# A change to a kernel

A Trainium2 kernel in raw Bass. Each change is traced through the code before it is run; then its result is given, and at the end why.

## The inputs

From the reference program:

~~~python
kernel_name = 'mk_perceiver_d1_seqx_r4_b5f8c8'
~~~

The reference program's inputs, by name, type and shape:

~~~text
x: float32 [64, 32, 256]
ctx_768: float32 [64, 257, 192]
L0_xattn_Wq: float32 [256, 256]
L0_xattn_bq: float32 [256]
L0_xattn_Wk: float32 [192, 256]
L0_xattn_bk: float32 [256]
L0_xattn_Wv: float32 [192, 256]
L0_xattn_bv: float32 [256]
L0_xattn_Wo: float32 [256, 256]
L0_xattn_bo: float32 [256]
L0_attn_W: float32 [256, 256]
L0_attn_proj: float32 [256]
L0_attn_concat_w: float32 [256, 512]
L0_attn_concat_b: float32 [256]
L0_ffn_Wg: float32 [8, 256]
L0_ffn_W1: float32 [8, 1024, 256]
L0_ffn_b1: float32 [8, 1024]
L0_ffn_Wo: float32 [256, 512]
L0_ffn_bo: float32 [256]
~~~

## The kernel

This version passes the check below. Parts that the changes do not touch are left out, as marked.

~~~python
from contextlib import ExitStack
import numpy as np
import concourse.bass as bass
from concourse import mybir
ALU = mybir.AluOpType
ACT = mybir.ActivationFunctionType
AX = mybir.AxisListType
F32 = mybir.dt.float32
F32R = mybir.dt.float32r
F16 = mybir.dt.float16
I32 = mybir.dt.int32
T, NQ, C, CK, NK = 64, 32, 256, 192, 257
NKP = 258
NT = T * NQ
NTILE = NT // 128
CLAMP = 10000.0
EPS = 1e-5
NEG = float(np.finfo(np.float32).min)
E, HF = 8, 512
NPAIR = T // 2
CH = 2
NS = 39
BASE = 16512
KB = 1024
C_ID = 0
C_GM = 128
C_OM = 132
C_R = 136
C_MN = 168
C_M01 = 232
C_IOTA = 234
C_U = 242
C_I128 = 370
C_ONE = 498
C_PE = 626
C_TH = 627
C_TOK = 643
C_END = 659
# ... lines 39 to 56 left out
def build(nc, d, out, vx_d, y_d, g_d):
    ctx = ExitStack()
    with ctx:
        def sem(name):
            return ctx.enter_context(nc.semaphore(name))
        B = [ctx.enter_context(nc.psum_tensor(f"bank{i}", [128, 512], F32)) for i in range(8)]
        top = [0]
        def area(start, end):
            top[0] = [BASE + int(start * KB), BASE + int(end * KB)]
        def put(name, shape, dt=F32):
            size = 2 if dt == F16 else 4
            for n in shape[1:]:
                size *= n
            size = -(-size // 32) * 32
            at, end = top[0]
            assert at + size <= end, (name, at + size - end)
            top[0][0] += size
            return nc.alloc_sbuf_tensor_at(name, shape, dt, offset=at)
# ... lines 75 to 96 left out
        OT = put("OT", [128, 2, NT])
# ... lines 98 to 112 left out
        s_t0 = sem("s_t0")
        s_t0e = sem("s_t0e")
        s_q = sem("s_q")
        s_qe = sem("s_qe")
        s_bd = sem("s_bd")
        s_wh = sem("s_wh")
        s_wl = sem("s_wl")
        s_cx = [sem("s_cx0"), sem("s_cx1")]
        s_hi = sem("s_hi")
        s_lo = sem("s_lo")
        s_vx = sem("s_vx")
        s_vxe = sem("s_vxe")
        s_vz = sem("s_vz")
        s_vd = sem("s_vd")
        s_vc = sem("s_vc")
        s_vb = [sem("s_vb0"), sem("s_vb1")]
        s_v1 = sem("s_v1")
        s_base = sem("s_base")
        s_basee = sem("s_basee")
        s_xbb = sem("s_xbb")
        s_ws = sem("s_ws")
        s_wsh = sem("s_wsh")
        s_wsd = sem("s_wsd")
        s_k = sem("s_k")
        s_v = sem("s_v")
        s_s = sem("s_s")
        s_t = sem("s_t")
        s_tt = sem("s_tt")
        s_o = sem("s_o")
        s_ot = sem("s_ot")
        s_cl = sem("s_cl")
        s_nm = sem("s_nm")
        s_pte = [sem("s_pte0"), sem("s_pte1")]
        s_kl = sem("s_kl")
        s_ttl = sem("s_ttl")
        s_vz2 = sem("s_vz2")
        s_qb = sem("s_qb")
        s_qbl = sem("s_qbl")
        s_pz = sem("s_pz")
        s_cm = sem("s_cm")
        s_rc = sem("s_rc")
        s_rm = sem("s_rm")
        s_m = sem("s_m")
        s_ke = sem("s_ke")
        s_pe = sem("s_pe")
        s_ve = sem("s_ve")
        s_tte = sem("s_tte")
        s_ex = sem("s_ex")
        s_pt = sem("s_pt")
        s_ote = sem("s_ote")
        area(27, 107)
        qh = put("qh", [128, 4, T, NQ])
        ql = put("ql", [128, 2, T, NQ])
        QH = put("QH", [128, 2, 4, 128], F32R)
        QL = put("QL", [128, 2, 2, 128], F32R)
        xnT = put("xnT", [128, 2, 512])
        qT = put("qT", [128, 2, 512])
        wA = put("wA", [128, 2, 2 * C])
        wH = put("wH", [128, 2, 2 * C], F32R)
        wL = put("wL", [128, 2, 2 * C], F32R)
        Wq = put("Wq", [128, 2, C])
        base = put("base", [128, C])
        c256 = put("c256", [128, 2, T])
        area(22.5, 27)
        lA = put("lA", [128, 2, 2, NKP], F32R)
        area(137, 139)
        Mb = put("Mb", [128, 2, C])
        area(139, 207.75)
        cx = put("cx", [128, 2, 2, 2, NKP])
        hA = put("hA", [128, 2, 2, 2, NKP], F32R)
        vx = put("vx", [T, 2, 4, 65], F32R)
        Vs = put("Vs", [128, 3, 2, 4, 65])
        Vw = put("Vw", [128, 2, CH, 260])
        Vbd = put("Vbd", [96, 2, CH, 260], F32R)
        KS = put("KS", [128, 2, 4, NKP], F32R)
        Sc = put("Sc", [128, 2, 4, NK])
        Pm = put("Pm", [128, 2, 4, NK])
        PT = put("PT", [128, 2, 2, 4, 128])
        mx = put("mx", [128, 2, 4])
        nm = put("nm", [128, 2, 4])
        Pt = put("Pt", [128, 2, 96])
        PTt = put("PTt", [96, 2, 128], F32R)
        rc = put("rc", [128, 2, 4])
        rm = put("rm", [128, 2, 4, 4])
        xa = xb
        cf = cst
        gm = cf[:, C_GM:C_GM + 4]
        om = cf[:, C_OM:C_OM + 4]
        pP = [B[2], B[3]]
        pT = [B[4], B[5]]
        pO = [B[6], B[7]]
        NST = 16
        def whalves(n):
            if n == 0:
                return [WaR[:, w, :, :].rearrange("p k n -> p (k n)") for w in range(2)]
            return [WcR[:, w, n - 1, :] for w in range(2)]
        with nc.Block() as block:
            @block.sync
            def _(sp):
                for g in range(4):
                    sp.dma_start(xa[:, 4 * g:4 * g + 4, :],
                                 d["x"].rearrange("(n a) b c -> (a b) n c", a=4)[:, 4 * g:4 * g + 4, :]
                                 ).then_inc(s_x[g], 16)
                sp.dma_start(cst[:, :], d["cst"]).then_inc(s_c, 16)
                sp.dma_start(Wq[:, :, :], d["Wq"].rearrange("(k p) n -> p k n", p=128)).then_inc(s_c, 16)
                sp.dma_start(bcol[:, :], d["bcol"]).then_inc(s_c, 16)
                for i, w in enumerate(("Wk", "Wv")):
                    o = i * C
                    sp.dma_start(wA[:, 0, o:o + C], d[w][0:128, :]).then_inc(s_w, 16)
                    sp.dma_start(wA[0:64, 1, o:o + C], d[w][128:192, :]).then_inc(s_w, 16)
                    sp.dma_start(wA[64:128, 1, o:o + C], d[w][128:192, :]).then_inc(s_w, 16)
                sp.dma_start(c256[:, 0, :], d["c256"][0:128, :]).then_inc(s_w, 16)
                sp.dma_start(c256[0:64, 1, :], d["c256"][128:192, :]).then_inc(s_w, 16)
                sp.dma_start(Wo[:, :, :], d["xWo"].rearrange("(k p) n -> p k n", p=128)).then_inc(s_w, 16)
                sp.dma_start(bcc[:, :, :], bcast(d["brow"], 128)).then_inc(s_w, 16)
                def load_ctx(j):
                    if j >= 2:
                        sp.wait_ge(s_lo, 2 * (j - 1))
                    s = s_cx[j % 2]
                    src = d["ctxT"]
                    sp.dma_start(cx[:, j % 2, 0, :, :], src[2 * j:2 * j + 2, 0:128, :].rearrange("b p n -> p b n")).then_inc(s, 16)
                    for h in range(2):
                        sp.dma_start(cx[64 * h:64 * h + 64, j % 2, 1, :, :],
                                     src[2 * j:2 * j + 2, 128:192, :].rearrange("b p n -> p b n")).then_inc(s, 16)
                load_ctx(0)
                load_ctx(1)
                sp.wait_ge(s_vz, 1)
                sp.dma_start(vx_d.rearrange("w g t c -> (w g t c)").rearrange("(p n) -> p n", p=128),
                             Vw[:, :, :, :].rearrange("p a b c -> p (a b c)")).then_inc(s_vz2, 16)
                sp.wait_ge(s_vz2, 16)
                sp.wait_ge(s_vxe, 2)
                sp.wait_ge(s_v1, 3)
                for w in range(2):
                    sp.dma_start(bass.AP(tensor=vx_d.tensor, offset=w * 4 * T * 260,
                                         ap=[[260, T], [T * 260 + 65, 4], [1, 65]]), vx[:, w, :, :].bitcast(F32)).then_inc(s_vd, 16)
                sp.wait_ge(s_vd, 32)
                def load_vb(c):
                    if c >= 2:
                        sp.wait_ge(s_vc, c - 1)
                    for n, w in enumerate((0, 1, 0)):
                        sp.dma_start(Vw[32 * n:32 * n + 4, c % 2, :, :], vx_d[w, :, CH * c:CH * c + CH, :]
                                     ).then_inc(s_vb[c % 2], 16)
                load_vb(0)
                load_vb(1)
                xbd = d["x"].rearrange("t (n b) c -> b t n c", b=2)
                for j in range(2, NPAIR):
                    load_ctx(j)
                    load_vb(j)
                    if j == 3:
                        sp.wait_ge(s_wl, 1)
                        sp.dma_start(wA[:, 0, :].rearrange("p (k n) -> p k n", k=2),
                                     d["aW"].rearrange("(k p) n -> p k n", p=128)).then_inc(s_w2, 16)
                        sp.dma_start(wA[:, 1, :], d["cwT"][0:128].rearrange("p k n -> p (k n)")).then_inc(s_w2, 16)
                        sp.dma_start(WgT[:, :, :], d["WgT"].rearrange("(k p) n -> p k n", p=128)).then_inc(s_w2, 16)
                    if j == 10:
                        sp.wait_ge(s_wsd, 4)
                        sp.dma_start(wA[:, 0, :], d["cwT"][128:256].rearrange("p k n -> p (k n)")).then_inc(s_ws, 16)
                    if j == 22:
                        sp.wait_ge(s_t0, 8)
                        sp.dma_start(xb[0:64, :, :], xbd[0]).then_inc(s_xb, 16)
                        sp.dma_start(xb[64:128, :, :], xbd[1]).then_inc(s_xb, 16)
            @block.gpsimd
            def _(g):
                g.memset(epw[:, 0, :], EPS).then_inc(s_ep, 1)
                g.memset(epw[:, 1, :], -0.5).then_inc(s_ep, 1)
                g.memset(Vw[:, :, :, :], 0.0).then_inc(s_vz, 1)
                g.memset(Vs[:, :, :, :, 64:65], 1.0).then_inc(s_v1, 1)
                g.memset(vx[:, 0, :, 64:65].bitcast(F32), 1.0).then_inc(s_v1, 1)
                g.memset(vx[:, 1, :, 64:65].bitcast(F32), 0.0).then_inc(s_v1, 1)
                g.memset(Pt[:, :, :], 0.0).then_inc(s_pz, 1)
                def rstd(c):
                    k = slice(4 * c, 4 * c + 4)
                    g.wait_ge(s_mv, 4 * c + 4)
                    if c == 0:
                        g.wait_ge(s_ep, 2)
                    g.tensor_tensor(rs[:, k], mv[:, k, 1], epw[:, 0, k], ALU.add).then_inc(s_ep, 1)
                    g.wait_ge(s_ep, 3 + c)
                    g.tensor_tensor(rs[:, k], rs[:, k], epw[:, 1, k], ALU.pow).then_inc(s_rs, 1)
                    g.wait_ge(s_rs, c + 1)
                def wlow(n, h):
                    g.wait_ge(s_wsh, n + 1)
                    hi, lo = whalves(n)
                    c = slice(256 * h, 256 * h + 256)
                    g.tensor_tensor(lo[:, c], wA[:, n % 2, c], hi[:, c].bitcast(F32), ALU.subtract).then_inc(s_wsd, 1)
                    g.wait_ge(s_wsd, 2 * n + h + 1)
                rstd(0)
                def split(j, n):
                    b = j % 2
                    if n == 0:
                        g.wait_ge(s_cx[b], 48 * (j // 2 + 1))
                        if j >= 2:
                            g.wait_ge(s_v, 2 * (j - 1))
                    if n < 2:
                        g.tensor_scalar(hA[:, b, n, :, :], cx[:, b, n, :, :], 1.0, None, ALU.mult).then_inc(s_hi, 1)
                    elif n == 2:
                        g.wait_ge(s_hi, 2 * j + 2)
                        g.tensor_tensor(lA[:, b, :, :], cx[:, b, 0, :, :], hA[:, b, 0, :, :].bitcast(F32), ALU.subtract
                                        ).then_inc(s_lo, 1)
                    else:
                        g.wait_ge(s_lo, 2 * j + 1)
                        g.tensor_tensor(hA[64:128, b, 1, :, :], cx[64:128, b, 1, :, :],
                                        hA[64:128, b, 1, :, :].bitcast(F32), ALU.subtract).then_inc(s_lo, 1)
                        g.wait_ge(s_lo, 2 * j + 2)
                def spread(i):
                    if i % 16 == 0:
                        g.wait_ge(s_bd, 12 * (i // 16 + 1))
                    if i >= 2:
                        g.wait_ge(s_s, 4 * (i - 1))
                    g.tensor_tensor(QH[:, i % 2, :, :].rearrange("p g (h q) -> p g h q", h=4),
                                    qh[:, :, i, :].unsqueeze(2).broadcast_to([128, 4, 4, NQ]),
                                    gm.unsqueeze(1).unsqueeze(3).broadcast_to([128, 4, 4, NQ]), ALU.mult
                                    ).then_inc(s_qb, 1)
                    g.tensor_tensor(QL[:, i % 2, :, :].rearrange("p g (h q) -> p g h q", h=4),
                                    ql[:, :, i, :].unsqueeze(2).broadcast_to([128, 2, 4, NQ]),
                                    gm.unsqueeze(1).unsqueeze(3).broadcast_to([128, 2, 4, NQ]), ALU.mult
                                    ).then_inc(s_qb, 1)
                for j in range(2):
                    for n in range(4):
                        split(j, n)
                for i in range(T):
                    if i == 0:
                        spread(0)
                        g.wait_ge(s_pz, 1)
                    if i + 1 < T:
                        spread(i + 1)
                    j, n = (i + 3) // 2 if i % 2 else (i + 2) // 2, 0 if i % 2 else 2
                    go = 2 <= j < NPAIR
                    if go:
                        split(j, n)
                    g.wait_ge(s_ex, 4 * i + 4)
                    if i >= 2:
                        g.wait_ge(s_tt, i - 1)
                    g.tensor_copy(Pt[:, i % 2, :].rearrange("p (w g) -> p w g", w=3)[:, :, 0:4],
                                  Pm[:, i % 2, :, NK - 1].unsqueeze(1).broadcast_to([128, 3, 4])).then_inc(s_pt, 1)
                    if i % 16 == 2 and i < 48:
                        rstd(i // 16 + 1)
                    if i in (10, 12, 14, 16, 30, 32):
                        m = (10, 12, 14, 16, 30, 32).index(i)
                        wlow(m // 2, m % 2)
                    if i == 47:
                        g.wait_ge(s_xb, 32)
                        g.wait_ge(s_basee, 1)
                    if 47 <= i < 47 + NTILE:
                        m = i - 47
                        g.tensor_tensor(xb[:, m, :], xb[:, m, :], base[:, :], ALU.add).then_inc(s_xbb, 1)
                        g.wait_ge(s_xbb, m + 1)
                    if go:
                        g.wait_ge(s_pt, i + 1)
                        split(j, n + 1)
            @block.vector
            def _(v):
                def stats(c):
                    v.wait_ge(s_x[c], 16)
                    for n in range(4 * c, 4 * c + 4):
                        v.bn_stats(st[:, n, :], xa[:, n, :]).then_inc(s_st, 1)
                    for n in range(4 * c, 4 * c + 4):
                        v.wait_ge(s_st, n + 1)
                        v.bn_aggr(mv[:, n, :], st[:, n, :]).then_inc(s_mv, 1)
                def xnorm(c):
                    v.wait_ge(s_mv, 4 * c + 4)
                    v.wait_ge(s_rs, c + 1)
                    for n in range(4 * c, 4 * c + 4):
                        v.tensor_scalar(xa[:, n, :], xa[:, n, :], mv[:, n, 0:1], rs[:, n:n + 1],
                                        ALU.subtract, ALU.mult).then_inc(s_xn, 1)
                def qevac(c):
                    for m in range(2):
                        v.wait_ge(s_q, 2 * c + m + 1)
                        if c:
                            v.wait_ge(s_bd, 12 * c)
                        v.tensor_scalar(qT[:, m, :], pT[m][:, :], bcol[:, m:m + 1], 0.25, ALU.add, ALU.mult
                                        ).then_inc(s_qe, 1)
                def qsplit(c, n):
                    m, n = n // 6, n % 6
                    k = slice(16 * c, 16 * c + 16)
                    gg = n % 2
                    r = slice(64 * gg, 64 * gg + 64)
                    o = slice(64 * (1 - gg), 128 - 64 * gg)
                    src = qT[r, m, :].rearrange("p (t b) -> p t b", b=NQ)
                    v.wait_ge(s_qe, 2 * c + m + 1)
                    if n < 2:
                        v.tensor_copy(qh[r, 2 * m + gg, k, :].bitcast(F32R), src).then_inc(s_bd, 1)
                    elif n < 4:
                        v.tensor_copy(qh[o, 2 * m + gg, k, :].bitcast(F32R), src).then_inc(s_bd, 1)
                    else:
                        v.wait_ge(s_bd, 12 * c + 6 * m + gg + 1)
                        v.tensor_tensor(ql[r, m, k, :], src, qh[r, 2 * m + gg, k, :], ALU.subtract).then_inc(s_bd, 1)
                stats(0)
                v.wait_ge(s_w, 16 * 10)
                v.wait_ge(s_c, 48)
                v.tensor_copy(wH[:, :, :], wA[:, :, :]).then_inc(s_wh, 1)
                v.wait_ge(s_wh, 1)
                v.tensor_tensor(wL[:, :, :], wA[:, :, :], wH[:, :, :].bitcast(F32), ALU.subtract).then_inc(s_wl, 1)
                xnorm(0)
                v.wait_ge(s_vx, 1)
                vs = B[6][0:T, 0:C].rearrange("p (g c) -> p g c", g=4)
                v.tensor_copy(vx[:, 0, :, 0:64], vs).then_inc(s_vxe, 1)
                v.wait_ge(s_vxe, 1)
                v.tensor_tensor(vx[:, 1, :, 0:64], vs, vx[:, 0, :, 0:64].bitcast(F32), ALU.subtract).then_inc(s_vxe, 1)
                v.wait_ge(s_base, 1)
                v.tensor_tensor(base[:, :], B[7][:, 0:C], bcc[:, 0, :], ALU.add).then_inc(s_basee, 1)
                qevac(0)
                for n in range(12):
                    qsplit(0, n)
                def clip(i, g):
                    v.wait_ge(s_s, 4 * i + g + 1)
                    v.tensor_scalar(Sc[:, i % 2, g, :], B[g % 2][:, 0:NK], -CLAMP, -CLAMP, ALU.max, ALU.max,
                                    accum_out=mx[:, i % 2, g:g + 1]).then_inc(s_cl, 1)
                def negmax(i, p):
                    v.wait_ge(s_cl, 4 * i + 2 * p + 2)
                    sc = Sc[:, i % 2, 2 * p:2 * p + 2, :].rearrange("p a b -> p (a b)")
                    v.tensor_scalar(sc, sc, CLAMP, None, ALU.min).then_inc(s_cm, 1)
                    v.tensor_scalar(nm[:, i % 2, 2 * p:2 * p + 2], mx[:, i % 2, 2 * p:2 * p + 2], CLAMP, -1.0,
                                    ALU.min, ALU.mult).then_inc(s_nm, 1)
                def ptevac(i):
                    v.wait_ge(s_t, 2 * i + 1)
                    v.tensor_copy(PT[:, i % 2, 0, :, :].rearrange("p a b -> p (a b)"), pT[0][:, :]).then_inc(s_pte[0], 1)
                def klow(i, m):
                    v.wait_ge(s_ke, 4 * i + 2 * m + 2)
                    for gg in range(2):
                        r = slice(64 * gg, 64 * gg + 64)
                        o = slice(64 * (1 - gg), 128 - 64 * gg)
                        v.scalar_tensor_tensor(out=KS[o, i % 2, 2 * m + gg, :], in0=pP[(3 * i + m) % 2][r, 0:NKP],
                                               scalar=bcol[r, 2 + m:3 + m], in1=KS[r, i % 2, 2 * m + gg, :].bitcast(F32),
                                               op0=ALU.add, op1=ALU.subtract).then_inc(s_kl, 1)
                def taillow(i):
                    v.wait_ge(s_tte, i + 1)
                    n = 3 * (i + 2) + 1
                    v.tensor_tensor(PTt[64:96, i % 2, :], pP[n % 2][64:96, 384:512], PTt[64:96, i % 2, :].bitcast(F32),
                                    ALU.subtract).then_inc(s_ttl, 1)
                def vcopy(c):
                    v.wait_ge(s_vb[c % 2], 48 * (c // 2 + 1))
                    if c >= 2:
                        v.wait_ge(s_o, CH * (c - 1))
                    v.tensor_copy(Vbd[:, c % 2, :, :], Vw[0:96, c % 2, :, :]).then_inc(s_vc, 1)
                def otsum(i):
                    v.wait_ge(s_ot, i + 1)
                    v.tensor_reduce(OT[:, :, :].rearrange("p m (b t) -> p m b t", t=T)[:, :, :, i],
                                    pO[i % 2][:, 0:C].rearrange("p (m h q) -> p m q h", m=2, h=4), AX.X, ALU.add
                                    ).then_inc(s_ote, 1)
                def recip(i):
                    v.wait_ge(s_o, i + 1)
                    v.reciprocal(rc[:, i % 2, :], pO[i % 2][:, 0:260].rearrange("p (g c) -> p g c", g=4)[:, :, 64]
                                 ).then_inc(s_rc, 1)
                def rmask(i):
                    v.wait_ge(s_rc, i + 1)
                    v.tensor_tensor(rm[:, i % 2, :, :], rc[:, i % 2, :].unsqueeze(2).broadcast_to([128, 4, 4]),
                                    om.unsqueeze(1).broadcast_to([128, 4, 4]), ALU.mult).then_inc(s_rm, 1)
                def norm(i):
                    v.wait_ge(s_rm, i + 1)
                    v.tensor_tensor(Mb[:, i % 2, :].rearrange("p (g h c) -> p g h c", g=4, h=4),
                                    pO[i % 2][:, 0:260].rearrange("p (g c) -> p g c", g=4)[:, :, 0:64]
                                    .rearrange("p g (h c) -> p g h c", h=4),
                                    rm[:, i % 2, :, :].unsqueeze(3).broadcast_to([128, 4, 4, 16]), ALU.mult
                                    ).then_inc(s_m, 1)
                klow(0, 0)
                klow(0, 1)
                for i in range(T + 3):
                    if i < T:
                        clip(i, 0)
                    if i >= 3:
                        otsum(i - 3)
                    if 2 <= i < T + 2:
                        recip(i - 2)
                    if i < T:
                        clip(i, 1)
                    if 2 <= i < T + 2:
                        rmask(i - 2)
                    if i < T:
                        negmax(i, 0)
                    if i + 1 < T:
                        klow(i + 1, 0)
                    if 1 <= i <= T:
                        ptevac(i - 1)
                    if 2 <= i < T + 2:
                        norm(i - 2)
                    if i < T:
                        clip(i, 2)
                        clip(i, 3)
                        negmax(i, 1)
                    if i + 1 < T:
                        klow(i + 1, 1)
                    if 1 <= i <= T:
                        taillow(i - 1)
                    if i % 2 == 0 and i < T:
                        vcopy(i // 2)
                    if i < 48:
                        c = i // 16 + 1
                        if i % 16 == 2:
                            stats(c)
                        if i % 16 == 4:
                            xnorm(c)
                        if i % 16 == 7:
                            qevac(c)
                        if 8 <= i % 16 < 14:
                            for n in range(2):
                                qsplit(c, 2 * (i % 16 - 8) + n)
            @block.scalar
            def _(a):
                def qchunk(c):
                    for k in range(2):
                        a.wait_ge(s_t0, 2 * c + k + 1)
                        if c:
                            a.wait_ge(s_q, 2 * c)
                        a.activation(xnT[:, k, :], pT[k][:, :], ACT.Copy).then_inc(s_t0e, 1)
                qchunk(0)
                def kevac(i, m):
                    a.wait_ge(s_k, 2 * i + m + 1)
                    n = 3 * i + m
                    if m == 1 and i >= 2:
                        a.wait_ge(s_tt, i - 1)
                    for gg in range(2):
                        r = slice(64 * gg, 64 * gg + 64)
                        a.activation(KS[r, i % 2, 2 * m + gg, :], pP[n % 2][r, 0:NKP], ACT.Identity,
                                     bias=bcol[r, 2 + m:3 + m]).then_inc(s_ke, 1)
                def vevac(i):
                    a.wait_ge(s_v, i + 1)
                    n = 3 * i + 2
                    if i == 0:
                        a.wait_ge(s_v1, 3)
                    a.activation(Vs[:, i % 3, :, :, 0:64],
                                 pP[n % 2][:, :].rearrange("p (c g e) -> p c g e", c=2, g=4), ACT.Copy
                                 ).then_inc(s_ve, 1)
                def tevac(i):
                    a.wait_ge(s_tt, i + 1)
                    n = 3 * (i + 2) + 1
                    if i + 2 < T:
                        a.wait_ge(s_kl, 4 * (i + 2) + 4)
                    a.activation(PTt[:, i % 2, :], pP[n % 2][0:96, 384:512], ACT.Copy).then_inc(s_tte, 1)
                def ptevac(i):
                    a.wait_ge(s_t, 2 * i + 2)
                    a.activation(PT[:, i % 2, 1, :, :].rearrange("p a b -> p (a b)"), pT[1][:, :], ACT.Copy
                                 ).then_inc(s_pte[1], 1)
                def exps(i, g):
                    a.wait_ge(s_cm, 2 * i + g // 2 + 1)
                    a.wait_ge(s_nm, 2 * i + g // 2 + 1)
                    a.activation(Pm[:, i % 2, g, :], Sc[:, i % 2, g, :], ACT.Exp, bias=nm[:, i % 2, g:g + 1]
                                 ).then_inc(s_ex, 1)
                for i in range(-1, T + 2):
                    if i + 1 < T:
                        kevac(i + 1, 0)
                    if 0 <= i < T:
                        exps(i, 0)
                        exps(i, 1)
                    if i + 1 < T:
                        kevac(i + 1, 1)
                    if 1 <= i <= T:
                        ptevac(i - 1)
                    if 0 <= i < T:
                        exps(i, 2)
# ... lines 562 to 573 left out
            def _(t):
                t.wait_ge(s_c, 48)
                t.wait_ge(s_w, 16 * 10)
                for k in range(2):
                    K = 128 - 64 * k
# ... lines 579 to 584 left out
                def qturn(c):
                    for k in range(2):
                        if c:
                            t.wait_ge(s_pte[k], 16 * c - 10)
                        for j in range(4 * c, 4 * c + 4):
                            t.wait_ge(s_xn, j + 1)
                            mm = t.transpose(pT[k][:, 128 * (j % 4):128 * (j % 4) + 128], xa[:, j, 128 * k:128 * k + 128],
                                             ident)
                        mm.then_inc(s_t0, 1)
                def qproj(c):
                    t.wait_ge(s_t0e, 2 * c + 2)
                    for m in range(2):
                        if c:
                            t.wait_ge(s_pte[m], 16 * c - 9)
                        for k in range(2):
                            mm = t.matmul(pT[m][:, :], Wq[:, k, 128 * m:128 * m + 128], xnT[:, k, :],
                                          start=(k == 0), stop=(k == 1))
                        mm.then_inc(s_q, 1)
                def terms(b, bi):
                    hi0, hi1 = hA[:, b, 0, bi, :], hA[:, b, 1, bi, :]
                    lo0 = lA[:, b, bi, :]
                    return [(hi0, wH[:, 0, :]), (hi0, wL[:, 0, :]), (lo0, wH[:, 0, :]),
                            (hi1, wH[:, 1, :]), (hi1, wL[:, 1, :])]
                def wait_pp(n):
                    if n < 2:
                        return
                    i, r = (n - 2) // 3, (n - 2) % 3
                    if r == 2:
                        t.wait_ge(s_ve, i + 1)
                    else:
                        t.wait_ge(s_kl, 4 * i + 2 * r + 2)
                        if r == 1 and i >= 2:
                            t.wait_ge(s_ttl, i - 1)
                def kproj(i, m):
                    n = 3 * i + m
                    wait_pp(n)
                    t.wait_ge(s_lo, 2 * (i // 2 + 1))
                    for e, (c, w) in enumerate(terms((i // 2) % 2, i % 2)):
                        mm = t.matmul(pP[n % 2][:, 0:NKP], w[:, 128 * m:128 * m + 128], c, start=(e == 0), stop=(e == 4))
                    mm.then_inc(s_k, 1)
                def vproj(i):
                    n = 3 * i + 2
                    wait_pp(n)
                    for c in range(2):
                        for e, (x, w) in enumerate(terms((i // 2) % 2, i % 2)):
                            mm = t.matmul(pP[n % 2][:, C * c:C * c + C], x[:, 128 * c:128 * c + 128], w[:, C:2 * C],
                                          start=(e == 0), stop=(e == 4))
                    mm.then_inc(s_v, 1)
                def scores(i, p):
                    t.wait_ge(s_kl, 4 * i + 2 * p + 2)
                    t.wait_ge(s_qb, 2 * i + 2)
                    for gg in range(2):
                        if 4 * i + 2 * p >= 2:
                            t.wait_ge(s_cl, 4 * i + 2 * p - 1 + gg)
                        g = 2 * p + gg
                        r = slice(64 * gg, 64 * gg + 64)
                        t.matmul(B[gg][:, 0:NKP], QH[:, i % 2, g, :], KS[:, i % 2, g, :], start=True, stop=False)
                        t.matmul(B[gg][:, 0:NKP], QL[r, i % 2, p, :], KS[r, i % 2, g, :], start=False, stop=True
                                 ).then_inc(s_s, 1)
# ... lines 644 to 658 left out
                def tail(i):
                    t.wait_ge(s_pt, i + 1)
                    n = 3 * (i + 2) + 1
                    if i + 2 >= T:
                        t.wait_ge(s_ve, T)
                        t.wait_ge(s_ttl, i)
                    t.transpose(pP[n % 2][0:96, 384:512], Pt[:, i % 2, :], ident).then_inc(s_tt, 1)
# ... lines 666 to 678 left out
                def pvtail(i):
                    t.wait_ge(s_ttl, i + 1)
                    c = i // CH
                    t.wait_ge(s_vc, c + 1)
                    t.matmul(pO[i % 2][:, 0:260], PTt[:, i % 2, :], Vbd[0:96, c % 2, i % CH, :], start=False, stop=True,
                             skip_group_check=True).then_inc(s_o, 1)
                def gather(i):
                    t.wait_ge(s_m, i + 1)
                    for m in range(2):
                        mm = t.transpose(pO[i % 2][:, 128 * m:128 * m + 128], Mb[:, i % 2, 128 * m:128 * m + 128], ident)
                    mm.then_inc(s_ot, 1)
# ... lines 690 to 729 left out
        XY = put("XY", [128, 2, 4, 512])
        L = put("L", [128, 4, 64])
        sm = put("sm", [128, 3, 4])
        Ab = put("Ab", [128, 2, 4, 128])
        AT = put("AT", [128, 4, 128])
# ... lines 735 to 808 left out
        def bank(*key):
            return B[place[key] % 8]
        def w1(q, part):
            o = (q // 2) * 4096 + part * 2048 + (q % 2) * 1024
            return W1[:, o:o + 1024]
        PIECES = [[0, 1, 2], [3, 4, 5], [6, 7], [8, 9], [10, 11], [12, 13], [14, 15]]
        with nc.Block() as block:
            @block.sync
            def _(sp):
                sp.wait_ge(s_ote, T)
                for k in range(7):
                    for q in PIECES[k]:
                        if q >= 2:
                            sp.wait_ge(w_l, q - 1)
                        sp.dma_start(stg[:, q % 2, :], d["W1T"][q // 2, 128 * (q % 2):128 * (q % 2) + 128, :]
                                     ).then_inc(w_d[q % 2], 16)
                    c = k - 2
                    if 0 <= c < 4:
                        sp.wait_ge(f_yn, 4 * c + 4)
                        sp.dma_start(y_d.rearrange("(n p) c -> p n c", p=128)[:, 4 * c:4 * c + 4, :], yn[:, :, :]
                                     ).then_inc(f_yd, 16)
                sp.wait_ge(f_yd, 64)
# ... lines 831 to 835 left out
                def take(*key):
                    n = place[key]
                    if n >= 8:
                        _, s, val = uses[n - 8]
                        t.wait_ge(s, val)
                    return B[n % 8]
# ... lines 842 to 926 left out
            def _(v):
                cnt = [0]
                def link(ins):
                    cnt[0] += 1
                    ins.then_inc(u_ch, 1)
                    v.wait_ge(u_ch, cnt[0])
                def gate(c):
                    k = slice(4 * c, 4 * c + 4)
                    def bc(ap):
                        return ap.unsqueeze(2).broadcast_to([128, 4, E])
# ... lines 937 to 939 left out
                    v.wait_ge(f_gl, c + 1)
                    link(v.tensor_reduce(gs[:, 0, k], gl[:, k, :], AX.X, ALU.max))
                    v.tensor_tensor(gl[:, k, :], gl[:, k, :], bc(gs[:, 0, k]), ALU.subtract).then_inc(f_gs, 1)
                    v.wait_ge(f_ge, c + 1)
# ... lines 944 to 946 left out
                    for j in range(4 * c, 4 * c + 4):
                        v.max(g8[:, j, :], gl[:, j, :]).then_inc(f_gt, 1)
                    for j in range(4 * c, 4 * c + 4):
                        v.wait_ge(f_gt, 8 * c + j - 4 * c + 1)
# ... lines 951 to 971 left out
                for k in range(7):
# ... lines 973 to 986 left out
                    if 0 <= c < 4:
# ... lines 988 to 996 left out
                        v.wait_ge(u_l, 2 * c + 2)
                        link(v.tensor_reduce(sm[:, 0, :], L[:, :, :], AX.X, ALU.max))
                        v.tensor_tensor(L[:, :, :], L[:, :, :], sm[:, 0, :].unsqueeze(2).broadcast_to([128, 4, 64]),
                                        ALU.subtract).then_inc(u_sub, 1)
# ... lines 1001 to 1073 left out
            def _(g):
                g.wait_ge(s_ote, T)
                g.memset(Ab[:, :, :, :], 0.0).then_inc(u_az, 1)
                cnt = [0]
                def rstd(c, ready, done):
                    k = slice(4 * c, 4 * c + 4)
                    g.wait_ge(ready, 4 * c + 4)
                    g.tensor_tensor(rs[:, k], mv[:, k, 1], epw[:, 0, k], ALU.add).then_inc(u_e, 1)
                    cnt[0] += 1
                    g.wait_ge(u_e, cnt[0])
                    g.tensor_tensor(rs[:, k], rs[:, k], epw[:, 1, k], ALU.pow).then_inc(done, 1)
                def lows(q):
                    g.wait_ge(w_h, q + 1)
                    g.tensor_tensor(w1(q, 1), stg[:, q % 2, :], w1(q, 0).bitcast(F32), ALU.subtract).then_inc(w_l, 1)
                for k in range(7):
                    if k < 4:
                        rstd(k, u_mv, u_rs)
                    if 0 <= k - 1 < 4:
                        c = k - 1
                        for j in range(4):
                            g.wait_ge(u_ye, 4 * c + j + 1)
                            g.tensor_tensor(XY[:, c % 2, j, 0:C], XY[:, c % 2, j, 0:C], bcc[:, 1, :], ALU.add
                                            ).then_inc(u_cb, 1)
                    if 0 <= k - 2 < 4:
                        rstd(k - 2, f_mv, f_rs)
                    for q in PIECES[k]:
                        lows(q)
            @block.scalar
            def _(a):
                a.wait_ge(s_ote, T)
                def highs(q):
                    a.wait_ge(w_d[q % 2], 16 * (q // 2 + 1))
                    if q >= 10:
                        a.wait_ge(u_y, 8)
                    if q >= 12:
                        a.wait_ge(u_xy, 16)
                        a.wait_ge(u_b2, 16)
                    a.activation(w1(q, 0), stg[:, q % 2, :], ACT.Copy).then_inc(w_h, 1)
                for k in range(7):
                    c = k - 1
                    if 0 <= c < 4:
                        for m in range(2):
                            a.wait_ge(u_h, 2 * c + m + 1)
                            if c:
                                a.wait_ge(u_sc, c)
                            a.activation(hp[:, m, :], bank("h", c, m)[:, :], ACT.Tanh).then_inc(u_he, 1)
                    c = k - 2
                    if 0 <= c < 4:
                        a.wait_ge(u_at, c + 1)
                        if c:
                            a.wait_ge(u_o, 2 * c)
                        a.activation(AT[:, :, :].rearrange("p j n -> p (j n)"), bank("at", c)[:, :], ACT.Copy
                                     ).then_inc(u_ate, 1)
                    c = k - 1
                    if 0 <= c < 4:
                        for j in range(4):
                            a.wait_ge(u_xy, 4 * c + j + 1)
                            if c >= 2:
                                a.wait_ge(u_z, 2 * (c - 1))
                            a.activation(XY[:, c % 2, j, :], bank("xy", c, j)[:, :], ACT.Copy).then_inc(u_ye, 1)
                            if j == 0:
                                a.wait_ge(u_sub, c + 1)
                                a.activation(L[:, :, :], L[:, :, :], ACT.Exp).then_inc(u_ex, 1)
                    c = k - 2
                    if 0 <= c < 4:
                        for h in range(2):
                            a.wait_ge(u_z, 2 * c + h + 1)
                            a.activation(zs[:, h, :], zs[:, h, :], ACT.Tanh).then_inc(u_zt, 1)
                    c = k - 3
                    if 0 <= c < 4:
                        for h in range(2):
                            a.wait_ge(f_t, 2 * c + h + 1)
                            if c:
                                a.wait_ge(f_g, c)
                            a.activation(gh[:, h, :], bank("t3", c, h)[:, :], ACT.Copy).then_inc(f_hi, 1)
                    if k < 4:
                        for h in range(2):
                            a.wait_ge(u_t, 2 * k + h + 1)
                            if k:
                                a.wait_ge(u_xy, 4 * k)
                            a.activation(xTh[:, h, :], bank("t", k, h)[:, :], ACT.Copy).then_inc(u_te, 1)
                    for q in PIECES[k]:
                        highs(q)
                    c = k - 3
                    if 0 <= c < 4:
                        a.wait_ge(f_gs, c + 1)
                        a.activation(gl[:, 4 * c:4 * c + 4, :], gl[:, 4 * c:4 * c + 4, :], ACT.Exp).then_inc(f_ge, 1)
# ... lines 1161 to 1214 left out
        def tb(i):
            return B[2 + i % 2]
        def ab(i):
            return [(B[4], B[5]), (B[6], B[7]), (B[0], B[1])][i % 3]
        with nc.Block() as block:
            @block.sync
            def _(sp):
                sp.wait_ge(r_z, 1)
                sp.dma_start(b1r[0:8, :], d["b1"]).then_inc(w_b, 16)
                sp.dma_start(b1r[32:40, :], d["b1"]).then_inc(w_b, 16)
                sp.dma_start(WoT[:, :, :], d["fWoT"].rearrange("(k p) n -> p k n", p=128)).then_inc(w_o, 16)
                for i in range(NS):
                    sp.wait_ge(e_g, i + 1)
                    sp.dma_start(g_d[128 * i:128 * i + 128, :], gg[:, i % 2, :]).then_inc(e_gd[i % 2], 16)
                od = out.rearrange("t (n b) c -> n b t c", b=2)
                for j in range(NTILE):
                    sp.wait_ge(c_f, j + 1)
                    sp.dma_start(od[j], fo[:, j % 4, :]).then_inc(c_out[j % 4], 16)
                for s in c_out:
                    sp.wait_ge(s, 64)
            @block.gpsimd
            def _(g):
                g.memset(b1r[:, :], 0.0).then_inc(r_z, 1)
                g.wait_ge(r_iv, 1)
                g.wait_ge(f_yd, 64)
                for i in range(NS):
                    if i >= 3:
                        g.wait_ge(e_t, i - 2)
                    g.indirect_dma_start(out=Xg[:, i % 3, :], out_offset=None, in_=y_d,
                                         in_offset=bass.IndirectOffsetOnAxis(ap=inv[:, i:i + 1], axis=0)
                                         ).then_inc(e_x[i % 3], 16)
                g.wait_ge(e_gd[0], 16 * 20)
                g.wait_ge(e_gd[1], 16 * 19)
                g.wait_ge(e_h, NS)
                for j in range(NTILE):
                    if j >= 2:
                        g.wait_ge(c_z, j - 1)
                    for k in range(2):
                        g.indirect_dma_start(out=cg[:, j % 2, k, :], out_offset=None, in_=g_d,
                                             in_offset=bass.IndirectOffsetOnAxis(ap=pi[:, k, j:j + 1], axis=0)
                                             ).then_inc(c_g[j % 2], 16)
            def glu(v, i):
                v.wait_ge(e_sg, i + 1)
                if i >= 2:
                    v.wait_ge(e_gd[i % 2], 16 * (i // 2))
                v.tensor_tensor(gg[:, i % 2, :], ab(i)[0][:, :], sg[:, i % 2, :], ALU.mult).then_inc(e_g, 1)
            def final(v, j):
                v.wait_ge(c_o, j + 1)
                if j >= 4:
                    v.wait_ge(c_out[j % 4], 16 * (j // 4))
                v.tensor_tensor(fo[:, j % 4, :], B[4 + j % 4][:, 0:C], xb[:, j, :], ALU.add).then_inc(c_f, 1)
# ... lines 1266 to 1268 left out
                def link(ins):
                    cnt[0] += 1
                    ins.then_inc(r_c, 1)
                    v.wait_ge(r_c, cnt[0])
# ... lines 1273 to 1347 left out
            def _(a):
                def high(i):
                    a.wait_ge(e_t, i + 1)
                    if i >= 2:
                        a.wait_ge(e_h, i - 1)
                    a.activation(xh[:, i % 2, :, :].rearrange("p k n -> p (k n)"), tb(i)[:, 0:C], ACT.Copy
                                 ).then_inc(e_hi, 1)
                high(0)
                for i in range(NS):
                    if i + 1 < NS:
                        high(i + 1)
                    a.wait_ge(e_h, i + 1)
                    if i >= 2:
                        a.wait_ge(e_g, i - 1)
                    a.activation(sg[:, i % 2, :], ab(i)[1][:, :], ACT.Sigmoid).then_inc(e_sg, 1)
                for j in range(NTILE):
                    a.wait_ge(c_t, j + 1)
                    if j >= 2:
                        a.wait_ge(c_o, j - 1)
                    a.activation(zT[:, j % 2, :], B[j % 2][:, :], ACT.Copy).then_inc(c_te, 1)
            @block.tensor
            def _(t):
                t.wait_ge(u_ch, 73)
                M = Mk[:, :, :].rearrange("p n e -> p (n e)")
# ... lines 1372 to 1384 left out
                def turn(i):
                    t.wait_ge(e_x[i % 3], 16 * (i // 3 + 1))
                    if i >= 2:
                        t.wait_ge(e_lo, i - 1)
                    for k in range(2):
                        mm = t.transpose(tb(i)[:, 128 * k:128 * k + 128], Xg[:, i % 3, 128 * k:128 * k + 128], ident)
                    mm.then_inc(e_t, 1)
# ... lines 1392 to 1409 left out
                def back(j):
                    t.wait_ge(c_z, j + 1)
                    if j >= 2:
                        t.wait_ge(c_te, j - 1)
                    for m in range(4):
                        mm = t.transpose(B[j % 2][:, 128 * m:128 * m + 128], zc[:, j % 2, 128 * m:128 * m + 128], ident)
                    mm.then_inc(c_t, 1)
# ... lines 1417 to 1429 left out
def bcast(ap, n, row=False):
    if row:
        return bass.AP(tensor=ap.tensor, offset=ap.offset, ap=[[0, n]] + list(ap.ap[1:]))
    return bass.AP(tensor=ap.tensor, offset=ap.offset, ap=[[0, n]] + list(ap.ap))
def kernel(**inputs):
# ... lines 1435 to 1460 left out
    d = {k: nc.dram_tensor("in_" + k, v.shape, F32, kind="ExternalInput").ap() for k, v in arrays.items()}
    out = nc.dram_tensor("out", [T, NQ, C], F32, kind="ExternalOutput").ap()
    vx_d = nc.dram_tensor("vx_d", [2, 4, T, 260], F32, kind="Internal").ap()
    y_d = nc.dram_tensor("y_d", [NT, C], F32, kind="Internal").ap()
    g_d = nc.dram_tensor("g_d", [NS * 128, HF], F32, kind="Internal").ap()
# ... lines 1466 to 1469 left out
~~~

## The check

Each version is built for the chip and then run in the instruction-level simulator with its race detector on. The run must end, and the outputs must be finite and agree with the reference within bounds. A version can fail by a data race, a semaphore race, a deadlock, NaN or inf, wrong values, a read of memory that it has not written, or a refusal by the build. The simulator fills memory that was never written with NaN and refuses most reads of bytes that still belong to an earlier tile. The race detector takes semaphore waits and drains, with what follows from them, as order. Queue order serves between TensorE's matmuls and transposes, except in the row-tile case below; on another engine it does not order a compute instruction's write after an earlier compute instruction's read, whatever the distance. It also counts as data races, when nothing orders them, two engines on one PSUM bank and 32-partition quadrant, reads included; two matmuls from different row tiles of one tiling mode into one bank and quadrant; and two Pool instructions in which different Q7 cores both read or both write the same 16 partitions, the cores being counted from each operand's start partition. A wait on an engine's compute instruction covers its earlier compute instructions. Most reads of SBUF or PSUM bytes last written under another tensor's name are refused, padding included.

## Change 1, to the kernel above

~~~diff
--- before.py
+++ after.py
@@ -310,6 +310,7 @@
                                         ).then_inc(s_lo, 1)
                     else:
                         g.wait_ge(s_lo, 2 * j + 1)
+                        g.wait_ge(s_qb, max(0, 4 * j - 2))
                         g.tensor_tensor(hA[64:128, b, 1, :, :], cx[64:128, b, 1, :, :],
                                         hA[64:128, b, 1, :, :].bitcast(F32), ALU.subtract).then_inc(s_lo, 1)
                         g.wait_ge(s_lo, 2 * j + 2)
@@ -339,6 +340,7 @@
                     go = 2 <= j < NPAIR
                     if go:
                         split(j, n)
+                        split(j, n + 1)
                     g.wait_ge(s_ex, 4 * i + 4)
                     if i >= 2:
                         g.wait_ge(s_tt, i - 1)
@@ -356,9 +358,6 @@
                         m = i - 47
                         g.tensor_tensor(xb[:, m, :], xb[:, m, :], base[:, :], ALU.add).then_inc(s_xbb, 1)
                         g.wait_ge(s_xbb, m + 1)
-                    if go:
-                        g.wait_ge(s_pt, i + 1)
-                        split(j, n + 1)
             @block.vector
             def _(v):
                 def stats(c):
~~~

### Trace

1. Hunks in order.
 - Hunk 1: inside `split(j, n)`, branch n = 3, adds `g.wait_ge(s_qb, max(0, 4 * j - 2))` between the `s_lo` wait and the subtract that rewrites `hA[64:128, b, 1, :, :]`. It touches semaphore `s_qb` on the Pool queue.
 - Hunk 2: in the T loop, `split(j, n + 1)` now follows `split(j, n)` directly, before the `s_ex`/`s_tt` waits and the `Pt` copy.
 - Hunk 3: removes the later `if go:` block, and with it `g.wait_ge(s_pt, i + 1)`.
 - No tensor, bank or shape is new.

2. Who raises `s_qb`? In the printed lines only `spread(i)` does: the `QH` multiply has `.then_inc(s_qb, 1)` and so has the `QL` multiply, so each call gives 2. The consumer `scores` waits `t.wait_ge(s_qb, 2 * i + 2)`, which counts exactly two per spread, so the numbering leaves no place for another producer. Both instructions are on gpsimd, the same queue as the new wait. After spreads 0..k the count is 2k + 2.

3. Steady state of hunk 1, in the T loop. For even i, `j = (i + 2) // 2`, `n = 2`, so split(j, 3) runs at i = 2j - 2.
 - i = 2: j = 2, threshold 6. Spreads 0, 1, 2, 3 have been issued (spread(i + 1) comes first in the trip), giving 8. Met.
 - i = 30: j = 16, threshold 62. Spreads 0..31 give 64. Met.
 - i = 60: j = 31, threshold 122. Spreads 0..61 give 124. Met.
 Within the loop the wait asks only for earlier instructions of its own queue.

4. Is split(j, 3) called anywhere else? Yes, in the prologue: `for j in range(2): for n in range(4): split(j, n)`. This stands before `for i in range(T):`, and `spread(0)` is called first inside that loop under `if i == 0:`.
 - j = 0, n = 3: threshold max(0, -2) = 0. Passes at once.
 - j = 1, n = 3: threshold max(0, 2) = 2. At that point no spread has been issued, so `s_qb` is 0.

5. Can the value 2 arrive from elsewhere while Pool stands at that wait? The producers are the `QH` and `QL` multiplies of `spread(0)`, which come later in Pool's own program. The sequencer takes Pool's instructions in program order, and the Trainium skill's PSUM page describes the GpSimdE queue as strict FIFO, so nothing behind the wait can be issued ahead of it. The wait can never be met, and Pool stops with split(1, 3) not issued.

6. Does Pool reach that point, or stop earlier on something else? `rstd(0)` needs `s_mv` 4 from `stats(0)` and the two `s_ep` memsets. split(0, 0) needs `s_cx[0]` 48: load_ctx(0) issues one plus two DMAs of 16. split(1, 0) needs `s_cx[1]` 48 from load_ctx(1). Neither has a `j >= 2` gate. split(1, 2) needs `s_hi` 4, and the n < 2 calls give it two per j. split(1, 3) then waits `s_lo` 3, given by 2 from j = 0 and 1 from split(1, 2). So Pool arrives at the new wait and stays there.

7. Consequences on other engines. `s_lo` stays at 3, so `kproj(2, m)`, which waits `2 * (2 // 2 + 1)` = 4, cannot run. More directly, `scores(0, p)` waits `s_qb` 2, which never comes. Then `clip(0, 0)` on the Vector engine waits `s_s` 1 for ever, and `exps`, `negmax` and the output chain behind them. The sync engine's load_ctx(3) wants `s_lo` 4 as well. The block cannot end.

8. Hunks 2 and 3 on their own. The removed `s_pt` wait is on Pool's own `Pt` copy, and the splits touch only `cx`, `hA`, `lA`. For odd i, split(j, 1) follows split(j, 0), whose `s_cx` wait covers the new `cx` data and whose `s_v` wait `2 * (j - 1)` covers the readers of the `hA` and `lA` half. For even i, split(j, 3) follows split(j, 2), with `s_hi` 2j + 2 and then `s_lo` 2j + 1. For i = 1, split(2, 0) waits `s_v` 2, which needs the projections of pair 0 and not the `Pt` copy that the move now precedes. No fault comes from the move.

9. Weighing. Lines left out in the tensor and scalar streams do not matter here, because the blocked producer sits behind the wait on the one Pool queue. The self-wait in the prologue at j = 1 holds on every schedule and comes before any output is written, so the forecast is that Pool waits for ever on its own later instruction and the run does not end.

Verdict before the run: it deadlocks (chance of passing: 2 in 100).

### Result

The version deadlocked.

~~~text
DeadlockException: Deadlock detected!
simulate(): machine quiescent with 28 timeline(s) still parked — deadlock:
  core 0 I-1247: parked on SemWait { wait: SyncWait { sync_type: semaphore, id: 140, ant_name: Some("s_s"), wait_mode: sem_ge_imm, wait_value: Some(1), wait_reg: None }, receive_overhead_ns: 7 }
  core 0 I-147: parked on SemWait { wait: SyncWait { sync_type: semaphore, id: 128, ant_name: Some("s_vc"), wait_mode: sem_ge_imm, wait_value: Some(1), wait_reg: None }, receive_overhead_ns: 0 }
  core 0 I-3557: parked on SemWait { wait: SyncWait { sync_type: semaphore, id: 138, ant_name: Some("s_k"), wait_mode: sem_ge_imm, wait_value: Some(3), wait_reg: None }, receive_overhead_ns: 8 }
[cut]
~~~

## Trying a fix

Steps 4 and 5 hold: `split(1, 3)` waits `s_qb` 2 before `spread(0)`. In the cut message, `s_s` 1 is `clip(0, 0)`, `s_vc` 1 is `load_vb(2)`, and `s_k` 3 is `kevac(1, 0)`. The repair must exempt the prologue splits and keep the in-loop gate and move.

~~~diff
--- before.py
+++ after.py
@@ -311,5 +311,6 @@
                     else:
                         g.wait_ge(s_lo, 2 * j + 1)
-                        g.wait_ge(s_qb, max(0, 4 * j - 2))
+                        if j >= 2:
+                            g.wait_ge(s_qb, 4 * j - 2)
                         g.tensor_tensor(hA[64:128, b, 1, :, :], cx[64:128, b, 1, :, :],
                                         hA[64:128, b, 1, :, :].bitcast(F32), ALU.subtract).then_inc(s_lo, 1)
~~~

Both prologue pairs now pass without a spread. For `j >= 2` the threshold is 2i + 2 at trip i = 2j - 2, while 2i + 4 increments stand earlier in the queue. The risk is the removed `s_pt` wait: the half-partition subtract uses other Q7 cores than full-width instructions do. Its wait for `s_lo` 2j + 1 covers every earlier Pool instruction, and `s_lo` 2j + 2 guards what follows, so a hidden race looks unlikely. Chance of passing: 95 in 100.

The patched version passed the check.

The pass confirms that exempting the prologue removes the self-wait and that the moved `split(j, n + 1)` runs clean without the `s_pt` wait; the patched version was not run on a chip. The printed part of the first message does not show Pool's own wait on `s_qb`; the pass of a patch that removes only the two prologue waits bears the cause out. The patch cures the fault and gives up no part of the move. In the loop the kept gate adds no order, since `s_lo` 2j + 1 already covers the spreads before it.

## Why change 1 failed

The rule comes from the in-order Pool queue: a wait there can count only on increments that stand before it, or that come from another engine without needing anything that stands behind the wait. Before the change, the prologue calls of `split` waited only on `s_cx`, `s_hi` and `s_lo`, raised by the sync queue's loads or by earlier Pool instructions. A chip would hang too: the Trainium skill's debugging page names unsatisfiable semaphore waits as a cause of hangs (not run).

The trace in hindsight. The forecast was right. Step 4 decided it, and step 5 closed the way out.

The recounts in steps 3 and 6 hold: 6 against 8, 62 against 64, 122 against 124, and `s_lo` 3. Step 8's finding that the move is harmless is borne out by the patched version, which keeps it.

To carry over. When a wait is added inside a helper, evaluate its threshold at every call site, prologue included, and check that the increments it needs do not stand later on the same queue, nor depend on anything that does.
